# A change to a kernel

A Trainium2 kernel in raw Bass. Each change is traced through the code before it is run; then its result is given, and at the end why.

## The inputs

From the reference program:

~~~python
kernel_name = 'mk_adj_resnorm_d4_adj_r2_1c5449'
~~~

The reference program's inputs, by name, type and shape:

~~~text
x: float32 [64, 128, 256]
adj: float32 [64, 128, 128]
nodemask: bool [64, 128]
L0_gnn_W: float32 [256, 512]
L1_gnn_Wq_w: float32 [256, 256]
L1_gnn_Wq_b: float32 [256]
L1_gnn_Wk_w: float32 [256, 256]
L1_gnn_Wk_b: float32 [256]
L1_gnn_Wv_w: float32 [256, 256]
L1_gnn_Wv_b: float32 [256]
L2_gnn_W_qkv: float32 [256, 1536]
L2_gnn_W_out: float32 [512, 256]
L2_gnn_b_out: float32 [256]
L3_gnn_Wv: float32 [256, 256]
L3_gnn_bv: float32 [256]
L3_gnn_aw: float32 [512, 1]
L3_gnn_ab: float32 [1]
L3_gnn_Wk: float32 [3, 256, 256]
L3_gnn_bk: float32 [3, 256]
~~~

## The kernel

This version passes the check below. Parts that the changes do not touch are left out, as marked.

~~~python
from contextlib import ExitStack
import numpy as np
import concourse.bass as bass
from concourse import mybir
F32 = mybir.dt.float32
F32R = mybir.dt.float32r
U8 = mybir.dt.uint8
ALU = mybir.AluOpType
ACT = mybir.ActivationFunctionType
AX = mybir.AxisListType
N = 128
D = 256
C = D // 128
G = 2
# ... lines 15 to 17 left out
LA = 0.33
EPS_DEG, EPS_LN, EPS_ROW = 1e-6, 1e-5, 1e-12
BIG = float(np.finfo(np.float32).max)
SLOPE = 0.2
BANK = {
    "m0": 7, "m1": 0, "aXT": 1, "aG": 4, "aV": 5, "aS": 3, "aPV0": 0, "aPV1": 4, "x2T": 4, "k0": 2, "k1": 0, "q0": 3,
    "q1": 7, "v0": 2, "v1": 7, "Se0": 6, "So0": 5, "Se1": 3, "So1": 0, "T00": 4, "T01": 7, "T10": 2, "T11": 3, "PV0": 4,
    "PV1": 7, "out": 5, "kXT": 5, "y20": 3, "y21": 6, "y010": 6, "y011": 1, "ksj": 0, "kT": 2,
}
DONE = """Lx0T LadjT0 Lx0 LadjT1 Lmask Ladj2 Ladj3 Sy mXhi mXlo mAhi mAlo mE0 mL0 mW1 mE1 mL1 mA1 mH1 mH2 mR mN aR aE aXT aXhi aXlo aXf
aGT aVlo aS aEx aP aPhi aPlo aPV1 aH1 aN x2T hXhi hXlo x2b k0 ek0 k1 ek1 q1 eq1 v1 ev1 gM ex exs mix S0 x00 M00 T00 eT00 x01 T01
eT01 PV0 ohi0 olo0 S1 E10 T10 x11 T11 eT11 PV1 ohi1 out1 hH1 hH2 hRs hN kXT kXhi kXlo ks y20 kyhi0 kylo0 Ty0 k1hi0 k1lo0 TT0 y21
kylo1 Ty1 k1hi1 k1lo1 kdg ksj kz kE kW kNm kT kThi kTlo kH1 kH2 yN""".split()
INNER_DONE = """mDeg mRdeg mSum mBn mRv aDen aRec aRden aBn aRsv gRow gM2 hR00 hR01 hR10 hR11 hBn hRsv kSc kSp kSl kDen kSum kBn kRsv kRsr""".split()
SETUP = "ident in_m in_p in_q in_a in_h in_k weights_mm weights_ev weights_hi weights_lo weights_pool gate edge_pe edge_act edge_dve edge_pool".split()
EDGE = {
    ("mW0", 1): 1, ("mA0", 1): 2, ("mW0", 2): 3, ("mA0", 2): 4, ("aG", 1): 5, ("aV", 1): 6, ("aV", 2): 7, ("aG", 2): 8,
    ("mA0", 3): 9, ("q0", 1): 10, ("aG", 3): 11, ("mW0", 4): 12, ("q0", 2): 13, ("mW0", 5): 14, ("v0", 2): 15,
# ... lines 36 to 42 stand in the diff
LOADS = {"m": 1, "p": 3, "q": 2, "a": 2, "h": 3, "k": 2 * HOPS}
def build(nc, x, xt, adj, adjt, mask, maskT, wm, wq, wk, wvT, bv, columns, wqkv, wout, bout, wkvT, kab, wk3, bk3_rows, out):
    pairs = x.shape[0] // G
    with ExitStack() as ctx:
        def sb(name, *shape, dt=F32):
            return ctx.enter_context(nc.sbuf_tensor(name, [128, *shape], dt))
        S = {n: ctx.enter_context(nc.semaphore(n)) for n in DONE + INNER_DONE + SETUP}
        bank = [ctx.enter_context(nc.psum_tensor(f"bank{b}", [128, 512], F32)) for b in range(8)]
        def parts(name, *shape):
            return sb(name + "_hi", *shape, dt=F32R), sb(name + "_lo", *shape, dt=F32R)
        Wm = parts("Wm", C, 2 * D)
        A = parts("A", C, D)
        Wv = parts("Wv", C, D)
        Wqkv = parts("Wqkv", C, 3, INNER)
        Wo = parts("Wo", INNER // 128, D)
        Wy2 = parts("Wy2", C, D + 2)
        Wy01 = parts("Wy01", C, 2 * D)
        ident, ones = sb("identity", 128), sb("ones", 2 * G)
# ... lines 61 to 71 left out
        x0, x1, x1b, x2, x2b, x3 = (sb(n, G, D) for n in "x0 x1 x1b x2 x2b x3".split())
        hh = {s: sb("h_" + s, G, D) for s in "mahk"}
        stats = {s: sb("stats_" + s, G, 6) for s in "mahk"}
        mv = {s: sb("mv_" + s, G, 2) for s in "mahk"}
        ve = {s: sb("ve_" + s, G) for s in "mahk"}
        rstd = {s: sb("rstd_" + s, G) for s in "mahk"}
# ... lines 78 to 96 left out
        kT = work[:, 1024:2048].rearrange("p (m n) -> p m n", m=4)
# ... lines 98 to 108 left out
        ksum = sb("ksum", G, D)
# ... lines 110 to 136 left out
        def _(sp):
            def load(signal, dst, src):
                sp.dma_start(dst, src).then_inc(S[signal], 16)
            def gate():
                sp.sem_inc(S["gate"], 1)
            def load_weight(signal, dst, src):
                load(signal, dst, src.rearrange("(c p) n -> p c n", p=128))
            def load_row(signal, dst, src):
                load(signal, dst, src.broadcast_to([128, D]))
# ... lines 146 to 215 left out
        def _(pool):
# ... lines 217 to 234 left out
            def low(pair, src, index, after):
                pool.wait_ge(S["weights_hi"], WEIGHT[after])
                return pool.tensor_tensor(pair[1][index], src, as_f32(pair[0][index]), ALU.subtract)
# ... lines 238 to 253 left out
            def do_mXlo(n):
                pool.wait_ge(S["mXhi"], n)
                pool.tensor_tensor(xT["m"][1][:], x0T[:], as_f32(xT["m"][0][:]), ALU.subtract).then_inc(S["mXlo"], 1)
            def do_mAlo(n):
                pool.wait_ge(S["mAhi"], n)
                pool.tensor_tensor(adjm[1][:], adj0T[:], as_f32(adjm[0][:]), ALU.subtract).then_inc(S["mAlo"], 1)
            def do_mR(n):
                pool.wait_ge(S["mH2"], n)
                pool.tensor_tensor(ve["m"][:], mv["m"][:, :, 1], eps_ln[:], ALU.add).then_inc(S["mRv"], 1)
                pool.wait_ge(S["mRv"], n)
                pool.tensor_tensor(rstd["m"][:], ve["m"][:], minus_half[:], ALU.pow).then_inc(S["mR"], 1)
            def do_x1b(n):
                before("aH1", n)
                pool.tensor_tensor(x1b[:], x1[:], bv_bc[:].unsqueeze(1).broadcast_to([128, G, D]), ALU.add)
            def do_aP(n):
                pool.wait_ge(S["LadjT1"], 16 * n)
                pool.wait_ge(S["aEx"], n)
                pool.tensor_tensor(ap[:], ae[:], adj1T[:], ALU.mult).then_inc(S["aP"], 1)
            def do_aPlo(n):
                pool.wait_ge(S["aPhi"], n)
                pool.tensor_tensor(aP[1][:], ap[:], as_f32(aP[0][:]), ALU.subtract).then_inc(S["aPlo"], 1)
            def do_aRs(n, edge=False):
                pool.tensor_tensor(ve["a"][:], mv["a"][:, :, 1], eps_ln[:], ALU.add).then_inc(S["aRsv"], 1)
                pool.wait_ge(S["aRsv"], n)
                mark(pool.tensor_tensor(rstd["a"][:], ve["a"][:], minus_half[:], ALU.pow), edge)
            def do_x2b(n):
                pool.tensor_tensor(x2b[:], x2[:], bout_bc[:].unsqueeze(1).broadcast_to([128, G, D]), ALU.add).then_inc(S["x2b"], 1)
            def do_gM(n):
# ... lines 282 to 287 left out
                for g in range(G):
                    last = pool.tensor_scalar(m2[:, g], mrow[:, g], mcol[:, g:g + 1], None, ALU.mult)
# ... lines 290 to 292 left out
                pool.tensor_scalar(mpos[:], m2[:], -BIG, BIG, ALU.mult, ALU.add).then_inc(S["gM"], 1)
            def do_exs(n):
                pool.wait_ge(S["ex"], n)
                pool.tensor_tensor(exs[:], ex[:], adj2[:], ALU.add).then_inc(S["exs"], 1)
            def do_mix(n):
                pool.wait_ge(S["exs"], n)
                pool.tensor_tensor(mix[:], exs[:], m2[:], ALU.mult).then_inc(S["mix"], 1)
            def do_hRs(n):
                pool.wait_ge(S["hH2"], n)
                pool.tensor_tensor(ve["h"][:], mv["h"][:, :, 1], eps_ln[:], ALU.add).then_inc(S["hRsv"], 1)
                pool.wait_ge(S["hRsv"], n)
                pool.tensor_tensor(rstd["h"][:], ve["h"][:], minus_half[:], ALU.pow).then_inc(S["hRs"], 1)
            def do_kdg(n):
                pool.wait_ge(S["ks"], n)
                pool.tensor_tensor(ksp[0][:], ks[:, :, 1], ones[:, 0:G], ALU.mult).then_inc(S["kSp"], 1)
                pool.tensor_tensor(kdg[0][:], ident[:].unsqueeze(1).broadcast_to([128, G, N]), ks[:, :, 1:2].broadcast_to([128, G, N]), ALU.mult)
                pool.wait_ge(S["kSp"], n)
                pool.tensor_tensor(ksl[:], ks[:, :, 1], as_f32(ksp[0][:]), ALU.subtract).then_inc(S["kSl"], 1)
                pool.wait_ge(S["kSl"], n)
                pool.tensor_tensor(kdg[1][:], ident[:].unsqueeze(1).broadcast_to([128, G, N]), ksl[:].unsqueeze(2).broadcast_to([128, G, N]), ALU.mult).then_inc(S["kdg"], 1)
            def do_kRs(n, edge=False):
                pool.wait_ge(S["kH2"], n)
                pool.tensor_tensor(shift["k"][:], mv["k"][:, :, 0], minus_one[:], ALU.mult)
                pool.tensor_tensor(ve["k"][:], mv["k"][:, :, 1], eps_ln[:], ALU.add).then_inc(S["kRsv"], 1)
                pool.wait_ge(S["kRsv"], n)
                pool.tensor_tensor(rstd["k"][:], ve["k"][:], minus_half[:], ALU.pow).then_inc(S["kRsr"], 1)
                pool.wait_ge(S["kRsr"], n)
                mark(pool.tensor_tensor(shift["k"][:], shift["k"][:], rstd["k"][:], ALU.mult), edge)
            ident_setup(); do_mXlo(1); do_mAlo(1); do_gM(1); do_mAlo(2); do_mXlo(2); do_mR(1)
            pool.wait_ge(S["in_a"], 16 * LOADS["a"]); pool.wait_ge(S["mN"], 1); do_x1b(1); do_mXlo(3); loQ(); do_mR(2); do_aP(1)
            do_aPlo(1); do_exs(1); loK(); do_x1b(2); pool.wait_ge(S["edge_dve"], EDGE["aH2", 1]); do_aRs(1, edge=True); do_mAlo(3)
            loW(); do_aP(2); do_mix(1); pool.wait_ge(S["in_h"], 16 * LOADS["h"]); do_x2b(1); do_mR(3); do_aPlo(2); do_mXlo(4)
            loH(); pool.wait_ge(S["edge_dve"], EDGE["aH2", 2]); do_aRs(2, edge=True); do_mAlo(4); do_aP(3); do_x1b(3); do_mR(4)
            do_mXlo(5); do_aPlo(3); do_mAlo(5); do_gM(2); do_exs(2); do_mix(2); do_hRs(1)
            pool.wait_ge(S["edge_dve"], EDGE["aH2", 3]); do_aRs(3); do_x2b(2); do_kdg(1); do_x1b(4); do_aP(4); do_mR(5)
# ... lines 328 to 337 left out
        def _(pe):
# ... lines 339 to 381 left out
            def warm(name, count):
                for _ in range(count):
                    pe.matmul(bank_of(name)[:], Wm[0][:, 0, 0:128], Wm[0][:, 0], start=True, stop=True)
            def transposes(name, src):
                b = bank_of(name).rearrange("p (c g n) -> p c g n", c=C, g=G)
                for c in range(C):
                    for g in range(G):
                        mm = pe.transpose(b[:, c, g], src[:, g, c * 128:(c + 1) * 128], ident[:])
                return mm
# ... lines 391 to 408 left out
            def heads_scores(g):
                for m in range(HEADS // 2):
                    for odd, b in ((0, bank_of(f"Se{g}")), (1, bank_of(f"So{g}"))):
                        rows = slice(64 * odd, 64 * odd + 64)
                        mm = pe.matmul(b[:, m * N:(m + 1) * N], qT[rows, m, g * N:(g + 1) * N],
                                       kT[rows, m, g * N:(g + 1) * N], start=True, stop=True)
# ... lines 415 to 441 left out
            def hop(g, columns, features):
                return product3(bank_of(f"y01{g}")[:, columns], part(kT_, every, g), part(features, every, g), first=False, skip=True)
# ... lines 444 to 455 left out
            def do_aXT(n):
                pe.wait_ge(S["mN"], n)
                transposes("aXT", x1).then_inc(S["aXT"], 1)
# ... lines 459 to 500 left out
                heads_scores(0).then_inc(S["S0"], 1)
            def do_T00(n):
                pe.wait_ge(S["M00"], n)
                heads_transpose(0, 0).then_inc(S["T00"], 1)
            def do_T01(n):
                heads_transpose(0, 1).then_inc(S["T01"], 1)
            def do_PV0(n):
                pe.wait_ge(S["eT00"], n)
                heads_values(0).then_inc(S["PV0"], 1)
            def do_out0(n):
                heads_out(0)
            def do_S1(n):
                heads_scores(1).then_inc(S["S1"], 1)
            def do_T10(n):
                heads_transpose(1, 0).then_inc(S["T10"], 1)
            def do_T11(n):
                heads_transpose(1, 1).then_inc(S["T11"], 1)
            def do_PV1(n):
                pe.wait_ge(S["eT11"], n)
# ... lines 520 to 528 stand in the diff
                hops_zero_one(0)
            def do_Ty0(n):
                hop(0, slice(D, 2 * D), ky2).then_inc(S["Ty0"], 1)
            def do_TT0(n):
                pe.wait_ge(S["k1lo0"], n)
                hop(0, slice(0, D), ky1).then_inc(S["TT0"], 1)
            def do_y21(n):
                pe.wait_ge(S["kXlo"], n)
                hop_two(1).then_inc(S["y21"], 1)
            def do_y011(n):
                hops_zero_one(1)
            def do_Ty1(n):
                pe.wait_ge(S["kTlo"], n)
                hop(1, slice(D, 2 * D), ky2).then_inc(S["Ty1"], 1)
            def do_TT1(n):
                pe.wait_ge(S["k1lo1"], n)
                hop(1, slice(0, D), ky1)
            def do_ksj_plain(n):
                pe.wait_ge(S["ks"], n)
                for g in range(G):
                    mm = pe.matmul(bank_of("ksj")[:, g * N:(g + 1) * N], ks[:, g, 1:2].broadcast_to([128, 128]), ident[:], start=True, stop=True)
                mm.then_inc(S["ksj"], 1)
# ... lines 551 to 555 left out
            def do_kT(n):
                pe.wait_ge(S["kNm"], n)
                for g in range(G):
                    mm = pe.transpose(bank_of("kT")[:, g * N:(g + 1) * N], kt[:, g], ident[:])
                mm.then_inc(S["kT"], 1)
# ... lines 561 to 570 left out
            pe.wait_ge(S["weights_pool"], WEIGHT["loQ"]); do_q1(1); pe.wait_ge(S["ek1"], 1); warm("aPV0", 5); do_aPV0(2)
# ... lines 572 to 575 left out
            pe.wait_ge(S["edge_dve"], EDGE["M10", 1]); do_T10(1); pe.wait_ge(S["mH1"], 4); do_T01(1); pe.wait_ge(S["hXlo"], 2)
            do_k1(2); pe.wait_ge(S["eT01"], 1); do_q1(2); pe.wait_ge(S["aEx"], 3); pe.wait_ge(S["edge_dve"], EDGE["M11", 1])
            do_T11(1); do_T00(1); do_k0(2); do_PV0(1); do_PV1(1); do_q0(2, edge=True); do_aPV0(3)
            pe.wait_ge(S["weights_lo"], WEIGHT["loO"]); pe.wait_ge(S["olo0"], 1); do_out0(1); do_aPV1(3); do_aXT(4)
            pe.wait_ge(S["weights_lo"], WEIGHT["loO"]); pe.wait_ge(S["edge_dve"], EDGE["olo1", 1]); do_out1(1)
            pe.wait_ge(S["aH1"], 3); pe.wait_ge(S["edge_act"], EDGE["eq0", 2]); do_S1(2); pe.wait_ge(S["hH1"], 1); do_S0(2)
            do_v1(2); do_aG(4); do_kXT(1); do_mW1(5); pe.wait_ge(S["ev1"], 2); do_mW0(5, edge=True)
            pe.wait_ge(S["weights_pool"], WEIGHT["loH"]); pe.wait_ge(S["weights_lo"], WEIGHT["loP"]); do_y21(1)
            pe.wait_ge(S["weights_pool"], WEIGHT["loH"]); pe.wait_ge(S["weights_lo"], WEIGHT["loP"])
            pe.wait_ge(S["edge_dve"], EDGE["x10", 2]); do_y20(1); pe.wait_ge(S["weights_pool"], WEIGHT["loH"])
            pe.wait_ge(S["aXf"], 4); do_y011(1); do_v0(2, edge=True); do_mA1(5); do_mA0(5, edge=True)
            pe.wait_ge(S["weights_pool"], WEIGHT["loH"]); pe.wait_ge(S["ks"], 1); do_y010(1); pe.wait_ge(S["aGT"], 4); do_x2T(3)
            pe.wait_ge(S["kylo0"], 1); do_aS(4); pe.wait_ge(S["weights_hi"], WEIGHT["hiP"]); pe.wait_ge(S["mH1"], 5); do_ksj(1)
            do_aV(4); do_T01(2); pe.wait_ge(S["aEx"], 4); do_T11(2); pe.wait_ge(S["edge_dve"], EDGE["M10", 2]); do_T10(2)
            pe.wait_ge(S["kz"], 1); pe.wait_ge(S["hXlo"], 3); do_k1(3); pe.wait_ge(S["eT01"], 2); do_q1(3); do_kT(1); do_T00(2)
            pe.wait_ge(S["eT11"], 2); do_q0(3); do_Ty1(1); do_Ty0(1); do_PV0(2); do_PV1(2); do_TT1(1); do_TT0(1); do_aPV0(4)
            pe.wait_ge(S["olo0"], 2); do_out0(2); do_aPV1(4); pe.wait_ge(S["edge_dve"], EDGE["olo1", 2]); do_out1(2)
            with pe.Fori(5, pairs) as t:
                do_k0(t - 2); do_v1(t - 2); pe.wait_ge(S["hH1"], t - 3); pe.wait_ge(S["kH1"], t - 4); do_S0(t - 2); do_S1(t - 2)
                pe.wait_ge(S["ev1"], t - 2); do_mW0(t + 1); do_aXT(t); do_kXT(t - 3); do_v0(t - 2); pe.wait_ge(S["x11"], t - 2)
                do_mW1(t + 1); do_aG(t); do_mA0(t + 1); do_y21(t - 3); do_y20(t - 3); do_mA1(t + 1); pe.wait_ge(S["aXf"], t)
                do_y011(t - 3); do_aV(t); pe.wait_ge(S["aGT"], t); do_x2T(t - 1); pe.wait_ge(S["mH1"], t + 1); do_T01(t - 2)
                pe.wait_ge(S["kylo0"], t - 3); do_aS(t); pe.wait_ge(S["kylo1"], t - 3); do_y010(t - 3); do_ksj(t - 3)
                pe.wait_ge(S["eT01"], t - 2); do_q1(t - 1); pe.wait_ge(S["aEx"], t); do_T11(t - 2); do_T00(t - 2); do_T10(t - 2)
                pe.wait_ge(S["kz"], t - 3); do_k1(t - 1); do_PV0(t - 2); pe.wait_ge(S["eq1"], t - 1); do_PV1(t - 2); do_kT(t - 3)
                do_q0(t - 1); pe.wait_ge(S["ek1"], t - 1); do_aPV0(t); pe.wait_ge(S["olo0"], t - 2); do_aPV1(t); do_out0(t - 2)
                do_Ty1(t - 3); do_Ty0(t - 3); do_out1(t - 2); do_TT1(t - 3); do_TT0(t - 3)
            do_k0(30); do_v1(30); pe.wait_ge(S["kH1"], 28); do_S0(30); do_S1(30); do_aXT(32); do_kXT(29); do_v0(30); do_aG(32)
            do_y21(29); do_y20(29); pe.wait_ge(S["aXf"], 32); do_y011(29); do_aV(32); pe.wait_ge(S["aGT"], 32); do_x2T(31)
            do_T01(30); pe.wait_ge(S["kylo0"], 29); do_aS(32); pe.wait_ge(S["kylo1"], 29); do_y010(29); do_ksj(29)
            pe.wait_ge(S["eT01"], 30); do_q1(31); pe.wait_ge(S["aEx"], 32); do_T11(30); do_T00(30); do_T10(30)
            pe.wait_ge(S["kz"], 29); do_k1(31); do_PV0(30); do_PV1(30); do_kT(29); do_q0(31); pe.wait_ge(S["ek1"], 31)
            do_aPV0(32); pe.wait_ge(S["olo0"], 30); do_aPV1(32); do_out0(30); do_Ty1(29); do_Ty0(29); do_out1(30); do_TT1(29)
            do_TT0(29); do_k0(31); do_v1(31); pe.wait_ge(S["kH1"], 29); do_S0(31); do_S1(31); do_kXT(30); do_v0(31); do_y21(30)
            do_y20(30); do_y011(30); do_x2T(32); do_T01(31); pe.wait_ge(S["kylo1"], 30); do_y010(30); do_ksj(30)
            pe.wait_ge(S["eT01"], 31); do_q1(32); do_T11(31); do_T00(31); pe.wait_ge(S["edge_act"], EDGE["ev0", 31]); do_T10(31)
            pe.wait_ge(S["kz"], 30); do_k1(32); do_PV0(31); do_PV1(31); do_kT(30); do_q0(32); pe.wait_ge(S["olo0"], 31)
            do_out0(31); do_Ty1(30); do_Ty0(30); do_out1(31); do_TT1(30); do_TT0(30); do_k0(32); do_v1(32)
            pe.wait_ge(S["kH1"], 30); do_S0(32); do_S1(32); pe.wait_ge(S["x01"], 32); warm("kXT", 4); do_kXT(31); do_v0(32)
# ... lines 615 to 623 stand in the diff
            def mark(instruction, edge):
                if edge:
                    instruction.then_inc(S["edge_act"], 1)
            def copy(dst, src):
                return act.activation(dst, src, ACT.Copy)
            def before(op, n, step=1):
                if not isinstance(n, int) or n > 1:
                    act.wait_ge(S[op], step * (n - 1))
            def hiM():
                act.wait_ge(S["in_m"], 16 * LOADS["m"])
                copy(Wm[0][:], wm_in)
                act.wait_ge(S["ident"], 3)
                copy(my[0][:, :, D:D + 2], ones[:].rearrange("p (g n) -> p g n", g=G)).then_inc(S["weights_hi"], 1)
            def hiV():
                act.wait_ge(S["in_a"], 16 * LOADS["a"])
                copy(Wv[0][:], wv_in)
                act.wait_ge(S["ident"], 3)
                copy(av[0][:, :, D:D + 2], ones[:].rearrange("p (g n) -> p g n", g=G)).then_inc(S["weights_hi"], 1)
# ... lines 642 to 702 left out
            def do_ek0(n):
                act.wait_ge(S["k0"], n)
                copy(kT[:, 0:2], chunks(bank_of("k0"))).then_inc(S["ek0"], 1)
            def do_ek1(n):
                copy(kT[:, 2:4], chunks(bank_of("k1"))).then_inc(S["ek1"], 1)
# ... lines 708 to 755 left out
            def do_kXhi(n):
                act.wait_ge(S["kXT"], n)
                copy(xT["k"][0][:], chunks(bank_of("kXT"))).then_inc(S["kXhi"], 1)
# ... lines 759 to 764 left out
            def do_kyhi1(n, edge=False):
                act.wait_ge(S["y21"], n)
                mark(copy(ky2[0][:, 1], bank_of("y21")[:, 0:D]), edge)
# ... lines 768 to 781 left out
            def do_kThi(n):
                act.wait_ge(S["kT"], n)
                copy(kT_[0][:], bank_of("kT")[:, 0:G * N].rearrange("p (g n) -> p g n", g=G)).then_inc(S["kThi"], 1)
            def do_yN(n):
                before("Sy", n, 16)
                for g in range(G):
                    last = act.activation(y[:, g], hh["k"][:, g], ACT.Identity, bias=shift["k"][:, g:g + 1], scale=rstd["k"][:, g:g + 1])
# ... lines 789 to 802 left out
            act.wait_ge(S["edge_dve"], EDGE["x10", 1]); do_E10(1); act.wait_ge(S["edge_pe"], EDGE["aG", 3]); do_aGT(3)
# ... lines 804 to 835 left out
            do_ex(31); do_E01(31); do_kXhi(30); do_E11(31, edge=True); act.wait_ge(S["edge_dve"], EDGE["x10", 31]); do_E10(31)
# ... lines 837 to 839 left out
            do_E11(32, edge=True); act.wait_ge(S["edge_dve"], EDGE["x10", 32]); do_E10(32); do_kyhi1(31); do_kyhi0(31)
# ... lines 841 to 845 left out
        def _(dve):
            def mark(instruction, edge):
                if edge:
                    instruction.then_inc(S["edge_dve"], 1)
# ... lines 850 to 854 left out
            def low(pair, src, index, after):
                dve.wait_ge(S["weights_hi"], WEIGHT[after])
                return dve.tensor_tensor(pair[1][index], src, as_f32(pair[0][index]), ALU.subtract)
# ... lines 858 to 863 left out
            def loP():
# ... lines 865 to 869 left out
                dve.tensor_scalar(ke2[:, 0:1], bank_cols[:, 3 * C + 1:3 * C + 2], kab_col[:, 0:1], None, ALU.add)
# ... lines 871 to 875 left out
            def loO():
                dve.wait_ge(S["weights_hi"], WEIGHT["hiO"])
                dve.scalar_tensor_tensor(out=Wo[1][:], in0=wo_in, scalar=LA, in1=as_f32(Wo[0][:]), op0=ALU.mult,
                                         op1=ALU.subtract).then_inc(S["weights_lo"], 1)
            def bk3():
                dve.wait_ge(S["in_k"], 16 * LOADS["k"])
                dve.tensor_tensor(bk3_bc[:], bk3_in[:, 0], bk3_in[:, 1], ALU.add).then_inc(S["weights_ev"], 1)
                dve.wait_ge(S["weights_ev"], 1)
                dve.tensor_tensor(bk3_bc[:], bk3_bc[:], bk3_in[:, 2], ALU.add).then_inc(S["weights_lo"], 1)
            def do_mL0(n):
                dve.wait_ge(S["mE0"], n)
                dve.tensor_tensor(my[1][:, 0, 0:D], bank_of("m0")[:, D:2 * D], as_f32(my[0][:, 0, 0:D]), ALU.subtract).then_inc(S["mL0"], 1)
            def do_mL1(n):
                dve.wait_ge(S["mE1"], n)
                dve.tensor_tensor(my[1][:, 1, 0:D], bank_of("m1")[:, D:2 * D], as_f32(my[0][:, 1, 0:D]), ALU.subtract).then_inc(S["mL1"], 1)
            def do_mH1(n):
# ... lines 892 to 898 left out
                for g in range(G):
                    last = dve.scalar_tensor_tensor(out=msum[:, g], in0=bank_of(f"m{g}")[:, 0:D], scalar=rdeg[:, g:g + 1],
                                                    in1=mx[:, g], op0=ALU.mult, op1=ALU.add)
                last.then_inc(S["mH1"], 1)
            def do_mH2(n):
                dve.wait_ge(S["mH1"], n)
                dve.wait_ge(S["Lx0"], 16 * n)
                for g in range(G):
                    last = dve.scalar_tensor_tensor(out=hh["m"][:, g], in0=msum[:, g], scalar=0.0, in1=x0[:, g], op0=ALU.max, op1=ALU.add)
                last.then_inc(S["mSum"], 1)
                dve.wait_ge(S["mSum"], n)
                for g in range(G):
                    last = dve.bn_stats(stats["m"][:, g], hh["m"][:, g])
# ... lines 912 to 914 left out
                for g in range(G):
                    last = dve.bn_aggr(mv["m"][:, g], stats["m"][:, g])
                last.then_inc(S["mH2"], 1)
            def do_mN(n):
                dve.wait_ge(S["mR"], n)
                before("aR", n)
                for g in range(G):
                    last = dve.tensor_scalar(x1[:, g], hh["m"][:, g], mv["m"][:, g, 0:1], rstd["m"][:, g:g + 1], ALU.subtract, ALU.mult)
                last.then_inc(S["mN"], 1)
            def do_aR(n):
                for g in range(G):
                    last = dve.tensor_tensor_reduce(aprod[:, g], x1[:, g], wrow_bc[:], 1.0, 0.0, ALU.mult, ALU.add, ar[:, g:g + 1])
                last.then_inc(S["aR"], 1)
            def do_aXlo(n):
                dve.wait_ge(S["aXhi"], n)
                dve.tensor_tensor(xT["a"][1][:], chunks(bank_of("aXT")), as_f32(xT["a"][0][:]), ALU.subtract).then_inc(S["aXlo"], 1)
            def do_aVlo(n):
                dve.tensor_tensor(av[1][:, :, 0:D], bank_of("aV")[:].rearrange("p (g n) -> p g n", g=G), as_f32(av[0][:, :, 0:D]),
                                  ALU.subtract).then_inc(S["aVlo"], 1)
            def do_aH1(n):
                dve.wait_ge(S["aE"], n)
                dve.wait_ge(S["aPV1"], n)
                for g in range(G):
                    last = dve.tensor_tensor(aden[:, g:g + 1], bank_of(f"aPV{g}")[:, D:D + 1], aer[:, g:g + 1], ALU.mult)
# ... lines 939 to 942 left out
                dve.tensor_tensor(arden[:], aden[:], aer[:], ALU.mult).then_inc(S["aRden"], 1)
                dve.wait_ge(S["aRden"], n)
                for g in range(G):
                    last = dve.scalar_tensor_tensor(out=hh["a"][:, g], in0=bank_of(f"aPV{g}")[:, 0:D], scalar=arden[:, g:g + 1],
                                                    in1=x1b[:, g], op0=ALU.mult, op1=ALU.add)
                last.then_inc(S["aH1"], 1)
            def do_aH2(n, edge=False):
                dve.wait_ge(S["aH1"], n)
                for g in range(G):
                    last = dve.bn_stats(stats["a"][:, g], hh["a"][:, g])
# ... lines 953 to 955 left out
                for g in range(G):
                    last = dve.bn_aggr(mv["a"][:, g], stats["a"][:, g])
                mark(last, edge)
            def do_aN(n):
                before("x2b", n)
                for g in range(G):
                    last = dve.tensor_scalar(x2[:, g], hh["a"][:, g], mv["a"][:, g, 0:1], rstd["a"][:, g:g + 1], ALU.subtract, ALU.mult)
                last.then_inc(S["aN"], 1)
            def do_hXlo(n):
                dve.wait_ge(S["hXhi"], n)
                dve.tensor_tensor(xT["h"][1][:], chunks(bank_of("x2T")), as_f32(xT["h"][0][:]), ALU.subtract).then_inc(S["hXlo"], 1)
            def do_x00(n):
                gate()
                for m in range(4):
                    h = 0 + m
                    last = dve.tensor_tensor_reduce(hs[:, 0, h], bank_of("Se0")[:, m * N:(m + 1) * N], mpos[:, 0],
                                                    1.0, BIG, ALU.add, ALU.min, hmn[:, 0, h:h + 1])
                last.then_inc(S["x00"], 1)
            def do_M00(n):
                dve.reciprocal(hr[:, 0, 0:4], hden[:, 0, 0:4]).then_inc(S["hR00"], 1)
                dve.wait_ge(S["hR00"], n)
                for h in range(0, 4):
                    last = dve.scalar_tensor_tensor(out=hs[:, 0, h], in0=hs[:, 0, h], scalar=hr[:, 0, h:h + 1], in1=mix[:, 0],
                                                    op0=ALU.mult, op1=ALU.add)
                last.then_inc(S["M00"], 1)
            def do_x01(n):
# ... lines 982 to 984 left out
                for m in range(4):
                    h = 4 + m
                    last = dve.tensor_tensor_reduce(hs[:, 0, h], bank_of("So0")[:, m * N:(m + 1) * N], mpos[:, 0],
                                                    1.0, BIG, ALU.add, ALU.min, hmn[:, 0, h:h + 1])
                last.then_inc(S["x01"], 1)
            def do_M01(n, edge=False):
# ... lines 991 to 993 left out
                for h in range(4, 8):
                    last = dve.scalar_tensor_tensor(out=hs[:, 0, h], in0=hs[:, 0, h], scalar=hr[:, 0, h:h + 1], in1=mix[:, 0],
                                                    op0=ALU.mult, op1=ALU.add)
                mark(last, edge)
            def do_olo0(n):
                dve.wait_ge(S["ohi0"], n)
                dve.tensor_tensor(oT[1][:, 0], by_four(bank_of("PV0")), as_f32(oT[0][:, 0]), ALU.subtract).then_inc(S["olo0"], 1)
            def do_x10(n, edge=False):
                gate()
                for m in range(4):
                    h = 0 + m
                    last = dve.tensor_tensor_reduce(hs[:, 1, h], bank_of("Se1")[:, m * N:(m + 1) * N], mpos[:, 1],
                                                    1.0, BIG, ALU.add, ALU.min, hmn[:, 1, h:h + 1])
                mark(last, edge)
            def do_M10(n, edge=False):
# ... lines 1009 to 1011 left out
                for h in range(0, 4):
                    last = dve.scalar_tensor_tensor(out=hs[:, 1, h], in0=hs[:, 1, h], scalar=hr[:, 1, h:h + 1], in1=mix[:, 1],
                                                    op0=ALU.mult, op1=ALU.add)
                mark(last, edge)
            def do_x11(n):
                dve.wait_ge(S["S1"], n)
                gate()
                for m in range(4):
                    h = 4 + m
                    last = dve.tensor_tensor_reduce(hs[:, 1, h], bank_of("So1")[:, m * N:(m + 1) * N], mpos[:, 1],
                                                    1.0, BIG, ALU.add, ALU.min, hmn[:, 1, h:h + 1])
                last.then_inc(S["x11"], 1)
            def do_M11(n, edge=False):
                dve.reciprocal(hr[:, 1, 4:8], hden[:, 1, 4:8]).then_inc(S["hR11"], 1)
                dve.wait_ge(S["hR11"], n)
                for h in range(4, 8):
                    last = dve.scalar_tensor_tensor(out=hs[:, 1, h], in0=hs[:, 1, h], scalar=hr[:, 1, h:h + 1], in1=mix[:, 1],
                                                    op0=ALU.mult, op1=ALU.add)
                mark(last, edge)
            def do_olo1(n, edge=False):
                dve.wait_ge(S["ohi1"], n)
                mark(dve.tensor_tensor(oT[1][:, 1], by_four(bank_of("PV1")), as_f32(oT[0][:, 1]), ALU.subtract), edge)
            def do_hH1(n):
                dve.wait_ge(S["out1"], n)
                dve.tensor_tensor(hh["h"][:], bank_of("out")[:].rearrange("p (g n) -> p g n", g=G), x2b[:], ALU.add).then_inc(S["hH1"], 1)
            def do_hH2(n):
                dve.wait_ge(S["hH1"], n)
                for g in range(G):
                    last = dve.bn_stats(stats["h"][:, g], hh["h"][:, g])
                last.then_inc(S["hBn"], 1)
                dve.wait_ge(S["hBn"], n)
                gate()
# ... lines 1044 to 1049 stand in the diff
                for g in range(G):
                    last = dve.tensor_scalar(x3[:, g], hh["h"][:, g], mv["h"][:, g, 0:1], rstd["h"][:, g:g + 1], ALU.subtract, ALU.mult)
                last.then_inc(S["hN"], 1)
            def do_kXlo(n):
                dve.wait_ge(S["kXhi"], n)
                dve.tensor_tensor(xT["k"][1][:], chunks(bank_of("kXT")), as_f32(xT["k"][0][:]), ALU.subtract).then_inc(S["kXlo"], 1)
            def do_ks(n):
                dve.wait_ge(S["kyhi0"], n)
                for g in range(G):
                    last = dve.tensor_tensor(ks[:, g], bank_of(f"y2{g}")[:, D:D + 2], ke2[:], ALU.add)
                last.then_inc(S["kSc"], 1)
                dve.wait_ge(S["kSc"], n)
                dve.tensor_scalar(ks5[:], ks[:, :, 0], SLOPE, None, ALU.mult).then_inc(S["ks"], 1)
            def do_kylo0(n):
                dve.tensor_tensor(ky2[1][:, 0], bank_of("y20")[:, 0:D], as_f32(ky2[0][:, 0]), ALU.subtract).then_inc(S["kylo0"], 1)
            def do_k1lo0(n):
                dve.wait_ge(S["k1hi0"], n)
                dve.tensor_tensor(ky1[1][:, 0], bank_of("y010")[:, D:2 * D], as_f32(ky1[0][:, 0]), ALU.subtract).then_inc(S["k1lo0"], 1)
            def do_kylo1(n):
                dve.tensor_tensor(ky2[1][:, 1], bank_of("y21")[:, 0:D], as_f32(ky2[0][:, 1]), ALU.subtract).then_inc(S["kylo1"], 1)
            def do_k1lo1(n):
                dve.wait_ge(S["k1hi1"], n)
                dve.tensor_tensor(ky1[1][:, 1], bank_of("y011")[:, D:2 * D], as_f32(ky1[0][:, 1]), ALU.subtract).then_inc(S["k1lo1"], 1)
            def do_kE(n):
                dve.wait_ge(S["kz"], n)
                dve.tensor_tensor(kz[:], kl[:], kl5[:], ALU.max).then_inc(S["kE"], 1)
            def do_kW(n):
                dve.wait_ge(S["kE"], n)
                dve.wait_ge(S["Ladj3"], 16 * n)
                for g in range(G):
                    last = dve.tensor_tensor_reduce(kw[:, g], kz[:, g], adj3[:, g], 1.0, EPS_ROW, ALU.mult, ALU.add, kden[:, g:g + 1])
                last.then_inc(S["kDen"], 1)
                dve.wait_ge(S["kDen"], n)
                dve.reciprocal(krden[:], kden[:]).then_inc(S["kW"], 1)
            def do_kTlo(n):
                dve.wait_ge(S["kThi"], n)
                dve.tensor_tensor(kT_[1][:], bank_of("kT")[:, 0:G * N].rearrange("p (g n) -> p g n", g=G), as_f32(kT_[0][:]), ALU.subtract).then_inc(S["kTlo"], 1)
            def do_kH1(n):
                dve.wait_ge(S["TT0"], n)
# ... lines 1089 to 1098 stand in the diff
                    last = dve.bn_stats(stats["k"][:, g], hh["k"][:, g])
                last.then_inc(S["kBn"], 1)
                dve.wait_ge(S["kBn"], n)
                gate()
                for g in range(G):
                    last = dve.bn_aggr(mv["k"][:, g], stats["k"][:, g])
                last.then_inc(S["kH2"], 1)
            loM(); do_mL1(1); do_mL0(1); dve.wait_ge(S["edge_pe"], EDGE["mA0", 1]); do_mH1(1); do_mH2(1); do_mN(1); loV(); loP()
            do_mL0(2); do_mL1(2); do_aXlo(1); dve.wait_ge(S["edge_pe"], EDGE["mA0", 2]); do_mH1(2); do_mH2(2)
            dve.wait_ge(S["weights_lo"], WEIGHT["loP"]); do_aR(1); do_mN(2); dve.wait_ge(S["edge_act"], EDGE["aVhi", 1])
            do_aVlo(1); do_aXlo(2); do_aH1(1); do_mL0(3); do_aH2(1, edge=True); do_aR(2)
            dve.wait_ge(S["edge_pool"], EDGE["aRs", 1]); do_aN(1); do_mL1(3); do_aVlo(2); do_hXlo(1)
            dve.wait_ge(S["edge_pe"], EDGE["mA0", 3]); do_mH1(3); do_mH2(3); loO(); do_mN(3); do_aH1(2); do_aXlo(3)
            dve.wait_ge(S["weights_pool"], WEIGHT["loW"]); do_x01(1); do_aH2(2, edge=True)
            dve.wait_ge(S["weights_pool"], WEIGHT["loW"]); dve.wait_ge(S["S1"], 1); do_x10(1, edge=True)
            dve.wait_ge(S["weights_pool"], WEIGHT["loW"]); do_x11(1); dve.wait_ge(S["weights_pool"], WEIGHT["loW"]); do_x00(1)
            dve.wait_ge(S["edge_act"], EDGE["E01", 1]); do_M01(1); dve.wait_ge(S["edge_pool"], EDGE["aRs", 2]); do_aN(2)
            do_mL0(4); do_mL1(4); do_M10(1, edge=True); do_mH1(4); do_hXlo(2); do_M00(1)
            dve.wait_ge(S["edge_act"], EDGE["E11", 1]); do_M11(1, edge=True); do_mH2(4); do_aR(3)
            dve.wait_ge(S["edge_act"], EDGE["aVhi", 3]); do_aVlo(3); do_olo0(1); bk3(); do_mN(4); do_olo1(1, edge=True); do_aH1(3)
            do_aXlo(4); do_hH1(1); do_hH2(1); dve.wait_ge(S["gM"], 2); do_x11(2); do_x01(2); do_hN(1); do_x00(2)
            do_aH2(3, edge=True); do_kXlo(1); do_x10(2, edge=True); do_mL1(5); do_M01(2); do_aN(3); do_mL0(5)
            dve.wait_ge(S["edge_act"], EDGE["kyhi1", 1]); do_kylo1(1); dve.wait_ge(S["weights_lo"], WEIGHT["loP"]); do_ks(1)
            do_M11(2); do_kylo0(1); dve.wait_ge(S["edge_pe"], EDGE["mA0", 5]); do_mH1(5); do_M10(2, edge=True); do_hXlo(3)
            do_kE(1); do_kW(1); do_M00(2); dve.wait_ge(S["edge_act"], EDGE["aVhi", 4]); do_aVlo(4); do_kTlo(1); do_mH2(5)
            do_aR(4); do_k1lo1(1); do_k1lo0(1); do_olo0(2); dve.wait_ge(S["weights_lo"], WEIGHT["bk3"]); do_kH1(1)
            do_olo1(2, edge=True); do_kH2(1); do_aH1(4); do_hH1(2); do_aH2(4); do_hH2(2); do_mN(5)
            with dve.Fori(5, pairs) as t:
                do_x01(t - 2); do_hN(t - 3); do_x11(t - 2); do_x10(t - 2); do_aXlo(t); do_x00(t - 2); do_mL0(t + 1)
                do_kXlo(t - 3); do_M01(t - 2); do_mL1(t + 1); do_M11(t - 2); do_aN(t - 1); do_mH1(t + 1); do_ks(t - 3)
                do_kylo0(t - 3); do_kylo1(t - 3); do_M10(t - 2); do_hXlo(t - 1); do_M00(t - 2); do_mH2(t + 1); do_kE(t - 3)
                do_kW(t - 3); do_aR(t); do_aVlo(t); do_mN(t + 1); do_olo0(t - 2); do_olo1(t - 2); do_kTlo(t - 3); do_aH1(t)
                do_k1lo1(t - 3); do_k1lo0(t - 3); do_aH2(t); do_hH1(t - 2); do_kH1(t - 3); do_hH2(t - 2); do_kH2(t - 3)
            do_x01(30); do_hN(29); do_x11(30); do_x10(30); do_aXlo(32); do_x00(30); do_kXlo(29); do_M01(30)
            dve.wait_ge(S["edge_act"], EDGE["E11", 30]); do_M11(30); do_aN(31); do_ks(29); do_kylo0(29); do_kylo1(29); do_M10(30)
            do_hXlo(31); do_M00(30); do_kE(29); do_kW(29); do_aR(32); do_aVlo(32); do_olo0(30); do_olo1(30); do_kTlo(29)
            do_aH1(32); do_k1lo1(29); do_k1lo0(29); do_aH2(32); do_hH1(30); do_kH1(29); do_hH2(30); do_kH2(29); do_x01(31)
            do_hN(30); do_x11(31); do_x10(31, edge=True); do_x00(31); do_kXlo(30); do_M01(31)
            dve.wait_ge(S["edge_act"], EDGE["E11", 31]); do_M11(31); do_aN(32); do_ks(30); do_kylo0(30); do_kylo1(30); do_M10(31)
            do_hXlo(32); do_M00(31); do_kE(30); do_kW(30); do_olo0(31); do_olo1(31); do_kTlo(30); do_k1lo1(30); do_k1lo0(30)
# ... lines 1139 to 1147 stand in the diff
    import concourse.bacc as bacc
    from concourse.bass_utils import run_bass_kernel_spmd
    a = {n: np.asarray(v) for n, v in inputs.items()}
    a["nodemask"] = a["nodemask"].view(np.uint8)
    a["nodemask_T"] = a["nodemask"].T
    aw = a["L3_gnn_aw"][:, 0]
    vectors = (a["L1_gnn_Wq_b"], a["L1_gnn_Wk_b"], a["L3_gnn_bv"], aw[:D], aw[D:])
    a["columns"] = np.stack([v.reshape(C, 128) for v in vectors]).transpose(2, 0, 1)
    x, adj = a["x"], a["adj"]
    pairs = x.shape[0] // G
    a["x_T"] = x.reshape(pairs, G, N, C, 128).transpose(0, 4, 3, 1, 2).reshape(pairs, 128, C * G * N)
    a["adj_rows"] = adj.reshape(pairs, G, N, N).transpose(0, 2, 1, 3).reshape(pairs, N, G * N)
    a["adj_T"] = adj.reshape(pairs, G, N, N).transpose(0, 3, 1, 2).reshape(pairs, N, G * N)
    w = a["L0_gnn_W"]
    a["L0_gnn_W"] = np.concatenate([w[:, :D].T, w[:, D:].T], axis=1)
    a["L1_gnn_Wv_w"] = a["L1_gnn_Wv_w"].T
    a["L3_gnn_Wv"] = a["L3_gnn_Wv"].T
    a["L2_gnn_W_qkv"] = a["L2_gnn_W_qkv"].reshape(D, HEADS, 3, DH).transpose(0, 2, 1, 3).reshape(D, 3 * INNER)
# ... lines 1166 to 1173 left out
~~~

## The check

Each version is built for the chip and then run in the instruction-level simulator with its race detector on. The run must end, and the outputs must be finite and agree with the reference within bounds. A version can fail by a data race, a semaphore race, a deadlock, NaN or inf, wrong values, a read of memory that it has not written, or a refusal by the build. The simulator fills memory that was never written with NaN and refuses most reads of bytes that still belong to an earlier tile. The race detector takes semaphore waits and drains, with what follows from them, as order. Queue order serves between TensorE's matmuls and transposes, except in the row-tile case below; on another engine it does not order a compute instruction's write after an earlier compute instruction's read, whatever the distance. It also counts as data races, when nothing orders them, two engines on one PSUM bank and 32-partition quadrant, reads included; two matmuls from different row tiles of one tiling mode into one bank and quadrant; and two Pool instructions in which different Q7 cores both read or both write the same 16 partitions, the cores being counted from each operand's start partition. A wait on an engine's compute instruction covers its earlier compute instructions. Most reads of SBUF or PSUM bytes last written under another tensor's name are refused, padding included.

## Change 1, to the kernel above

~~~diff
--- before.py
+++ after.py
@@ -36,7 +36,7 @@
     ("mA0", 5): 16, ("aVhi", 1): 1, ("E01", 1): 2, ("ev0", 1): 3, ("E11", 1): 4, ("aVhi", 3): 5, ("eq0", 2): 6,
     ("kyhi1", 1): 7, ("aVhi", 4): 8, ("E11", 30): 9, ("E11", 31): 10, ("ev0", 31): 11, ("E11", 32): 12, ("E00", 32): 13,
     ("ev0", 32): 14, ("aH2", 1): 1, ("aH2", 2): 2, ("x10", 1): 3, ("M10", 1): 4, ("M11", 1): 5, ("olo1", 1): 6,
-    ("aH2", 3): 7, ("x10", 2): 8, ("M10", 2): 9, ("olo1", 2): 10, ("x10", 31): 11, ("x10", 32): 12, ("M01", 32): 13,
+    ("aH2", 3): 7, ("x10", 2): 8, ("M10", 2): 9, ("olo1", 2): 10, ("x10", 31): 11, ("x10", 32): 12, ("M01", 32): 13, ("olo1", 32): 14,
     ("aRs", 1): 1, ("aRs", 2): 2, ("kRs", 31): 3, ("kRs", 32): 4,
 }
 WEIGHT = {"pRow": 1, "pA": 2, "pCol": 3, "hiM": 1, "hiV": 2, "hiW": 3, "hiP": 4, "hiQ": 5, "hiK": 6, "hiO": 7, "hiH": 8, "loM": 1, "loV": 2, "loP": 3, "loO": 4, "bk3": 5, "loQ": 1, "loK": 2, "loW": 3, "loH": 4}
@@ -520,9 +520,9 @@
                 heads_values(1).then_inc(S["PV1"], 1)
             def do_out1(n):
                 heads_out(1).then_inc(S["out1"], 1)
-            def do_kXT(n):
+            def do_kXT(n, source=x3):
                 pe.wait_ge(S["hN"], n)
-                transposes("kXT", x3).then_inc(S["kXT"], 1)
+                transposes("kXT", source).then_inc(S["kXT"], 1)
             def do_y20(n):
                 hop_two(0).then_inc(S["y20"], 1)
             def do_y010(n):
@@ -615,9 +615,9 @@
             pe.wait_ge(S["x00"], 32); warm("y21", 3); do_y21(31); do_y20(31); do_y011(31)
             pe.wait_ge(S["edge_dve"], EDGE["M01", 32]); do_T01(32); pe.wait_ge(S["kylo1"], 31); do_y010(31); do_ksj(31)
             do_T11(32); do_T00(32); pe.wait_ge(S["edge_act"], EDGE["ev0", 32]); do_T10(32); do_PV0(32); do_PV1(32); do_kT(31)
-            pe.wait_ge(S["olo0"], 32); do_out0(32); do_Ty1(31); do_Ty0(31); do_out1(32); do_TT1(31); do_TT0(31)
-            pe.wait_ge(S["hH1"], 32); warm("kXT", 17); do_kXT(32); warm("y21", 5); do_y21(32); do_y20(32); do_y011(32)
-            pe.wait_ge(S["kylo1"], 32); do_y010(32); do_ksj_plain(32); warm("kT", 11); do_kT(32); do_Ty1(32); do_Ty0(32); do_TT1(32)
+            pe.wait_ge(S["olo0"], 32); do_out0(32); pe.wait_ge(S["edge_dve"], EDGE["olo1", 32]); do_out1(32); do_Ty1(31); do_Ty0(31); do_TT1(31); do_TT0(31)
+            pe.wait_ge(S["hH1"], 32); warm("kXT", 12); do_kXT(32, x1); pe.wait_ge(S["kH1"], 31); warm("y21", 5); do_y21(32); do_y20(32); do_y011(32)
+            do_ksj_plain(32); pe.wait_ge(S["kylo1"], 32); do_y010(32); warm("kT", 4); do_kT(32); do_Ty1(32); do_Ty0(32); do_TT1(32)
             do_TT0(32)
         @block.scalar
         def _(act):
@@ -1044,6 +1044,11 @@
                 for g in range(G):
                     last = dve.bn_aggr(mv["h"][:, g], stats["h"][:, g])
                 last.then_inc(S["hH2"], 1)
+            def last_hN(n, dst):
+                dve.wait_ge(S["hRs"], n)
+                for g in range(G):
+                    last = dve.tensor_scalar(dst[:, g], hh["h"][:, g], mv["h"][:, g, 0:1], rstd["h"][:, g:g + 1], ALU.subtract, ALU.mult)
+                last.then_inc(S["hN"], 1)
             def do_hN(n):
                 dve.wait_ge(S["hRs"], n)
                 before("kH2", n)
@@ -1089,10 +1094,10 @@
                 for g in range(G):
                     last = dve.tensor_tensor(ksum[:, g], bank_of(f"y01{g}")[:, 0:D], bk3_bc[:], ALU.add)
                 last.then_inc(S["kH1"], 1)
-            def do_kH2(n):
+            def do_kH2(n, features=x3):
                 dve.wait_ge(S["kH1"], n)
                 for g in range(G):
-                    last = dve.scalar_tensor_tensor(out=hh["k"][:, g], in0=ksum[:, g], scalar=0.0, in1=x3[:, g], op0=ALU.max, op1=ALU.add)
+                    last = dve.scalar_tensor_tensor(out=hh["k"][:, g], in0=ksum[:, g], scalar=0.0, in1=features[:, g], op0=ALU.max, op1=ALU.add)
                 last.then_inc(S["kSum"], 1)
                 dve.wait_ge(S["kSum"], n)
                 for g in range(G):
@@ -1139,9 +1144,9 @@
             do_hH1(31); do_kH1(30); do_hH2(31); do_kH2(30); do_x01(32); do_hN(31); do_x11(32); do_x10(32, edge=True); do_x00(32)
             do_kXlo(31); do_M01(32, edge=True); dve.wait_ge(S["edge_act"], EDGE["E11", 32]); do_M11(32); do_ks(31); do_kylo0(31)
             do_kylo1(31); do_M10(32); dve.wait_ge(S["edge_act"], EDGE["E00", 32]); do_M00(32); do_kE(31); do_kW(31); do_olo0(32)
-            do_olo1(32); do_kTlo(31); do_k1lo1(31); do_k1lo0(31); do_hH1(32); do_kH1(31); do_hH2(32); do_kH2(31); do_hN(32)
-            do_kXlo(32); do_ks(32); do_kylo0(32); do_kylo1(32); do_kE(32); do_kW(32); do_kTlo(32); do_k1lo1(32); do_k1lo0(32)
-            do_kH1(32); do_kH2(32)
+            do_olo1(32, edge=True); do_kTlo(31); do_hH1(32); do_hH2(32); do_k1lo1(31); do_k1lo0(31)
+            last_hN(32, x1); do_kH1(31); do_kXlo(32); do_kH2(31); do_ks(32); do_kylo0(32); do_kylo1(32); do_kE(32); do_kW(32); do_kTlo(32); do_k1lo1(32); do_k1lo0(32)
+            do_kH1(32); do_kH2(32, x1)
 ARGS = ["x", "x_T", "adj_rows", "adj_T", "nodemask", "nodemask_T", "L0_gnn_W", "L1_gnn_Wq_w", "L1_gnn_Wk_w", "L1_gnn_Wv_w", "L1_gnn_Wv_b",
         "columns", "L2_gnn_W_qkv", "L2_gnn_W_out", "L2_gnn_b_out", "L3_gnn_Wv", "L3_gnn_ab", "L3_gnn_Wk", "L3_gnn_bk"]
 def kernel(**inputs):
~~~

### Trace

1. Hunks in order.
 - `EDGE` gains `("olo1", 32): 14`.
 - `do_kXT` takes a `source`, still writing bank 5.
 - PE tail: `do_out1(32)` (bank 5) moves ahead of `Ty1(31)` behind a wait on `edge_dve` 14. `kXT(32)` reads `x1`. A wait on `kH1` 31 is added. Warm counts change. `ksj_plain(32)` (bank 0) moves ahead of the `kylo1` wait and `y010` (bank 6).
 - New `last_hN` writes `dst` and raises `hN`.
 - `do_kH2` takes `features`.
 - DVE tail: `olo1(32)` gets an edge mark, `hH1(32); hH2(32)` precede `k1lo1(31); k1lo0(31)`, then `last_hN(32, x1)`, `kH1(31)`, `kXlo(32)`, `kH2(31)`, and at the end `kH2(32, x1)`.

2. The edge value. DVE marks near the end are `x10(31)`=11, `x10(32)`=12, `M01(32)`=13 and then `olo1(32, edge=True)`=14. The visible DVE loop marks nothing. All these increments come from DVE in queue order, so 14 is met only by `olo1(32)`. The count agrees.

3. Does `out1(32)` read complete `oT`? Formerly it followed `Ty1(31)`, which waits behind `kTlo(31)`, itself after `olo1(32)` on DVE. That cover is gone, and the wait for 14 replaces it. `olo1` waits `ohi1` at 32, so both the high and low parts are ready. Bank 5 holds `out`, `So0`, `kXT` and `aV`; `x01(32)` was waited for by PE before `kXT(31)`, and `y21(31)` waits `kXlo(31)`. Bank 5 is free.

4. Does the early `hH1(32)` overwrite `hh["h"]` while `hN(31)` reads it? DVE queue order is not enough here. `hH1(32)` waits `out1` at 32, and PE issued that after seeing edge 14, a DVE instruction after `hN(31)`. The write is therefore ordered. The moved `hH1` loses the cover of `k1hi1(31)` and `k1hi0(31)`, which concern banks 1 and 6; its input `x2b(32)` comes from Pool. The Pool tail is left out, so the exact link is not visible, but no printed wait that names Pool work was removed ahead of it.

5. Writers and readers of `x1`. `last_hN(32, x1)` replaces the contents written by `mN(32)`, the last layer-zero result. Readers of those contents:
 - `aXT(32)` on PE precedes `out1(32)`, for which `hH1(32)` waited.
 - `x1b(32)` on Pool feeds `aH1(32)`, far earlier; `last_hN` waits `hRs` 32, a later Pool instruction, which covers it.
 - `aR(32)` on DVE is the same-engine write-after-read case. `hRs(32)` waits `hH2(32)`, a DVE instruction after `aR(32)`, so waiting on `hRs` comes back round to cover it.

 No WAR remains. Shape and dtype match: `x1` and `x3` come from one `sb(n, G, D)` line.

6. `do_hN` had `before("kH2", n)` to protect `x3` from `kH2(31)`. `last_hN` lacks it, but it no longer writes `x3`; `kH2(31)` uses the default `features=x3`, intact from `hN(31)`. `kH2(32, x1)` and `transposes("kXT", x1)` read what `last_hN` wrote; PE waits `hN` 32, and DVE's `kH2(32)` waits `kH1` 32, far downstream of PE's use of `hN`.

7. Banks after the reorder. `warm("kXT", 12)` writes bank 5 after `hH1` 32, when the `out` read is done. `kH1(31)` reads banks 6 and 1 and now runs after `last_hN`, so `hN` 32 no longer implies it. Could `warm("y21")` in bank 6 collide with that read? The line `pe.wait_ge(S["kH1"], 31)` stands before it, and covers `y011(32)` in bank 1 as well. PE works only in bank 5 before that point.

8. `xT["k"]` at trip 32: `kXhi(32)` waits `kXT(32)`, which PE runs after `y010(31)`, the last reader for pair 31; `kXlo(32)` waits `kXhi`. `y21(32)` waits `kXlo` 32. Clean.

9. `ksj_plain(32)` waits `ks` 32 and writes bank 0. The last bank 0 reader is `kz(31)`; `kE(31)` waited for it before `ks(32)` on DVE. Bank 6 holds the `y21(32)` columns: `ks(32)` and `kylo1(32)` read them, with `kyhi1(32)` before `kyhi0` on ACT if the order at 31 repeats. The `kylo1` 32 wait stands immediately before `y010(32)`. `warm("kT", 4)` writes bank 2, last read by `kTlo(31)`, for which `Ty1(31)` waited.

10. Deadlock, the PE and DVE part. PE stops at edge 14; DVE reaches `olo1(32)` from `PV1(32)`, issued earlier. `kTlo(31)` needs `kT(31)`, also earlier. `hH1(32)` needs `out1(32)`, then `hH2(32)`. `k1lo1(31)` and `k1lo0(31)` need Ty1 and Ty0, which PE issues after `out1`. `kH1(31)` needs `TT0(31)`, fed by `k1lo0(31)`. PE waits `hN` 32 while DVE waits only for Pool's `hRs(32)`. No PE–DVE cycle appears.

11. Deadlock through Pool and ACT. `kH2(31)` moved behind `last_hN(32)` and `kXlo(32)`. If Pool had `kRs(31)` before `hRs(32)`, Pool would wait on `kH2(31)` while DVE waited on `hRs(32)`. If ACT had `yN(31)` before `kXhi(32)`, then `kXlo(32)` would wait on an ACT queue blocked by `kRs(31)`, which needs `kH2(31)`. Both queue tails (lines 328 to 337 and 841 to 845) are left out. The old DVE order had `hH2(32)` before `kH2(31)`, which favours Pool's `hRs(32)` first. The ACT order is open, and no printed line closes the cycle.

12. Write-after-read on `ksum`, `hh["k"]`, `mv["k"]`. `kH1(32)` rewrites `ksum` after `kH2(31)` read it; `kH2(31)` itself waits `kSum` 31, which follows those reads. `kH2(32)` against `yN(31)` and `kRs(31)` depends on ACT and Pool queues that the diff leaves alone; by then `k1lo0(32)` has waited for late ACT work.

13. Weighing. The riskiest new access is `last_hN` overwriting `x1`; its `hRs` wait closes it against Pool and DVE, and `out1` against PE. The bank 6 risk is closed by the `kH1` 31 wait. What remains is a possible hang if ACT issues `yN(31)` before `kXhi(32)`, or Pool `kRs(31)` before `hRs(32)`, which no printed line shows. The forecast is a pass, with a hang as the main alternative.

Verdict before the run: it passes the check (chance of passing: 72 in 100).

### Result

The version passed the check. It also gave the right result on a Trainium2 chip.

## Why change 1 passed

A near version failed with a data race:

~~~text
RaceCondition: Single-core race (core 0)
READ(oT_hi) without proper synchronization with prior op WRITE(oT_hi) which is Activation instruction #1850, but this READ is only synchronized with Activation instructions through #1849.
Prior Instruction I-3229 : ACT Activation wait:S[PV1]>=32 out=[dt.float32r@oT_hi_set+512:[[1024, 128], [1, 512]]] in=[dt.float32@bank7_set:[[512, 128], [1, 512]], 0, 1, 0] func=ActivationFunctionType.Copy  update:S[ohi1]++1
[cut]
~~~

From that version to this one:

~~~diff
--- before.py
+++ after.py
@@ -37,5 +37,5 @@
     ("kyhi1", 1): 7, ("aVhi", 4): 8, ("E11", 30): 9, ("E11", 31): 10, ("ev0", 31): 11, ("E11", 32): 12, ("E00", 32): 13,
     ("ev0", 32): 14, ("aH2", 1): 1, ("aH2", 2): 2, ("x10", 1): 3, ("M10", 1): 4, ("M11", 1): 5, ("olo1", 1): 6,
-    ("aH2", 3): 7, ("x10", 2): 8, ("M10", 2): 9, ("olo1", 2): 10, ("x10", 31): 11, ("x10", 32): 12, ("M01", 32): 13,
+    ("aH2", 3): 7, ("x10", 2): 8, ("M10", 2): 9, ("olo1", 2): 10, ("x10", 31): 11, ("x10", 32): 12, ("M01", 32): 13, ("olo1", 32): 14,
     ("aRs", 1): 1, ("aRs", 2): 2, ("kRs", 31): 3, ("kRs", 32): 4,
 }
@@ -616,6 +616,6 @@
             pe.wait_ge(S["edge_dve"], EDGE["M01", 32]); do_T01(32); pe.wait_ge(S["kylo1"], 31); do_y010(31); do_ksj(31)
             do_T11(32); do_T00(32); pe.wait_ge(S["edge_act"], EDGE["ev0", 32]); do_T10(32); do_PV0(32); do_PV1(32); do_kT(31)
-            pe.wait_ge(S["olo0"], 32); do_out0(32); do_out1(32); do_Ty1(31); do_Ty0(31); do_TT1(31); do_TT0(31)
-            pe.wait_ge(S["hH1"], 32); warm("kXT", 12); do_kXT(32, x1); warm("y21", 5); do_y21(32); do_y20(32); do_y011(32)
+            pe.wait_ge(S["olo0"], 32); do_out0(32); pe.wait_ge(S["edge_dve"], EDGE["olo1", 32]); do_out1(32); do_Ty1(31); do_Ty0(31); do_TT1(31); do_TT0(31)
+            pe.wait_ge(S["hH1"], 32); warm("kXT", 12); do_kXT(32, x1); pe.wait_ge(S["kH1"], 31); warm("y21", 5); do_y21(32); do_y20(32); do_y011(32)
             do_ksj_plain(32); pe.wait_ge(S["kylo1"], 32); do_y010(32); warm("kT", 4); do_kT(32); do_Ty1(32); do_Ty0(32); do_TT1(32)
             do_TT0(32)
@@ -1145,5 +1145,5 @@
             do_kXlo(31); do_M01(32, edge=True); dve.wait_ge(S["edge_act"], EDGE["E11", 32]); do_M11(32); do_ks(31); do_kylo0(31)
             do_kylo1(31); do_M10(32); dve.wait_ge(S["edge_act"], EDGE["E00", 32]); do_M00(32); do_kE(31); do_kW(31); do_olo0(32)
-            do_olo1(32); do_kTlo(31); do_hH1(32); do_hH2(32); do_k1lo1(31); do_k1lo0(31)
+            do_olo1(32, edge=True); do_kTlo(31); do_hH1(32); do_hH2(32); do_k1lo1(31); do_k1lo0(31)
             last_hN(32, x1); do_kH1(31); do_kXlo(32); do_kH2(31); do_ks(32); do_kylo0(32); do_kylo1(32); do_kE(32); do_kW(32); do_kTlo(32); do_k1lo1(32); do_k1lo0(32)
             do_kH1(32); do_kH2(32, x1)
~~~

The easiest place to break is `do_out1(32)`. In the kernel before the change it stood after `do_Ty1(31)`, whose `pe.wait_ge(S["kTlo"], n)` waits for DVE work queued after `do_olo1(32)`. `do_olo1` itself waits on `ohi1`, so that one wait ordered both halves of `oT` for group 1 before PE read them.

Change 1 moves `do_out1(32)` ahead of `do_Ty1(31)` and loses that cover. The new `pe.wait_ge(S["edge_dve"], EDGE["olo1", 32])` replaces it. Its value 14 follows the printed 11, 12 and 13, and only `do_olo1(32, edge=True)` brings the semaphore there.

The near version has the same move without the mark or the wait. Its message names an Activation copy from bank 7 that waits `S[PV1]>=32` and updates `S[ohi1]`, and a read of `oT_hi` ordered only through Activation #1849. The reader is not printed; it is likely a matmul of `do_out1(32)`, behind only the `olo0` wait.

The deciding rule, from the check and the message, is that a cross-engine read needs a wait that leads to the write. `pe.wait_ge(S["kH1"], 31)` before `warm("y21", 5)` orders the bank 6 and bank 1 reads of `do_kH1(31)` before PE's new writes; a version lacking only that line was not run.

The trace in hindsight. The forecast was right. Step 3 decided it: it found that "That cover is gone, and the wait for 14 replaces it", and that `olo1` waits on `ohi1`, which is the ordering whose loss the near run reports. Step 2's count of 11, 12, 13, 14 recounts correctly, and step 7 rightly credits the `kH1` wait.

Steps 8, 9, 11 and 12 lean on left-out lines, among them `kz`, the ends of the Pool and ACT queues, and the phrase "late ACT work". The pass settles step 11's open doubt: the run ends, so the feared cycle through `kRs(31)` or `yN(31)` does not occur. It also leaves step 4's unseen `x2b(32)` link without a reported race.

To carry over. When an instruction is moved ahead of another on its queue, list the waits it inherited from the one it passes, and check that a new wait reaches every writer of its operands, including writers on a third engine reached only through a chain.
